# A change to a kernel

A Trainium2 kernel in Tile for eight cores. Each change is traced through the code before it is run; then its result is given, and at the end why.

## The inputs

From the reference program:

~~~python
kernel_name = 'mk_adaln_d1_jaxref_r4_683526'
~~~

The reference program's inputs, by name, type and shape, before any split over the cores:

~~~text
L0_attn_hidden_states: bfloat16 [8, 512, 256]
L0_attn_Wq: bfloat16 [256, 256]
L0_attn_Wk_down: bfloat16 [64, 256]
L0_attn_Wv_down: bfloat16 [64, 256]
L0_attn_q_to_latent: bfloat16 [16, 16, 64]
L0_attn_v_up: bfloat16 [16, 64, 16]
L0_attn_Wout: bfloat16 [256, 256]
L0_ffn_gate_w: bfloat16 [16, 256]
L0_ffn_up_w: bfloat16 [16, 1024, 256]
L0_ffn_up_b: bfloat16 [16, 1024]
L0_ffn_gw: bfloat16 [16, 1024, 256]
L0_ffn_gb: bfloat16 [16, 1024]
L0_ffn_down_w: bfloat16 [16, 256, 1024]
L0_ffn_down_b: bfloat16 [16, 256]
L0_ffn_sh_gate_w: bfloat16 [512, 256]
L0_ffn_sh_up_w: bfloat16 [512, 256]
L0_ffn_sh_down_w: bfloat16 [256, 512]
L0_c: bfloat16 [8, 256]
L0_wmod: bfloat16 [256, 1536]
~~~

## The kernel

This version passes the check below.

~~~python
import numpy as np
from concourse import mybir
import concourse.bass as bass
AF = mybir.ActivationFunctionType
ALU = mybir.AluOpType
AX = mybir.AxisListType
BF = mybir.dt.bfloat16
F16 = mybir.dt.float16
F32 = mybir.dt.float32
I32 = mybir.dt.int32
G8 = [list(range(8))]
NP = 5
GRID = [-90.0, -17.0, -8.0, -4.0, -2.0, -1.0, 0.0, 0.25, 0.5, 0.75, 1.0, 1.25, 1.5, 2.0, 4.0, 8.0, 17.0]
def input_shard_spec():
    c = ("core_a", "core_b", "hbm")
    return {
        "L0_attn_hidden_states": (c, None, None),
        "L0_c": (c, None),
        "L0_ffn_up_w": (c, None, None),
        "L0_ffn_up_b": (c, None),
        "L0_ffn_gw": (c, None, None),
        "L0_ffn_gb": (c, None),
        "L0_ffn_down_w": (c, None, None),
        "L0_ffn_down_b": (c, None),
    }
def _pack(cols, dt):
    off, parts, o = {}, [], 0
    for n, a in cols.items():
        off[n] = (o, a.shape[1])
        o += a.shape[1]
        parts.append(a)
    return np.ascontiguousarray(np.concatenate(parts, 1)).astype(dt), off
def _consts():
    p = np.arange(128)
    c, e, k = p // 32, (p // 16) % 2, p % 16
    e2, b2 = p // 64, p % 64
    early = {
        "me": (((p // 16) % 2) == 0).astype(float)[:, None] * 0.125,
        "mo": (((p // 16) % 2) == 1).astype(float)[:, None] * 0.125,
    }
    h = {}
    h["comb"] = ((e[:, None] == e[None]) & (k[:, None] == k[None])).astype(float)
    h["combh"] = -0.5 * h["comb"]
    h["esum"] = ((e[:, None] == e[None]) & (c[:, None] == 0)).astype(float)
    h["tri"] = ((e2[:, None] == e2[None]) & (b2[:, None] < b2[None])).astype(float)
    h["blk1"] = (e2[:, None] == e2[None]).astype(float)
    h["iota"] = np.tile(np.arange(512.0)[None], (128, 1))
    h["sid"] = np.repeat((p[:, None] + 128 * np.arange(4)[None]), 64, axis=1).astype(float)
    s4 = np.zeros((128, 32))
    for r in range(4):
        s4[r] = (np.arange(32) // 16) == (r % 2)
    h["sel4"] = s4
    h["blkb"] = (64.0 * b2)[:, None]
    f = {}
    f["pick"] = ((c[:, None] == 0) & (k[:, None] == 0) & (e[:, None] == e2[None])).astype(float)
    g = np.array(GRID)
    w = g[1:] - g[:-1]
    dlo = np.concatenate([[g[0]], g[1:16] - g[:15]])
    dst = np.concatenate([[w[0]], w[1:] - w[:-1]])
    f["tab"] = np.stack([dlo[k], dst[k]], 1)
    f["thr0"] = g[k][:, None]
    f["kv"] = (k / 16.0)[:, None]
    f["stepv"] = np.tile(np.array([1.0 / 16**n for n in range(1, NP)])[None], (128, 1))
    return _pack(early, np.float32), _pack(h, np.float16), _pack(f, np.float32)
def kernel(tc, ins, outs):
    nc = tc.nc
    V, S, P, T = nc.vector, nc.scalar, nc.gpsimd, nc.tensor
    I = {k.replace("L0_attn_", "").replace("L0_ffn_", "").replace("L0_", ""): v for k, v in ins.items()}
    out = outs[0]
    (etab, eoff), (htab, hoff), (ftab, foff) = _consts()
    edram = nc.inline_tensor(etab)
    hdr = nc.inline_tensor(htab)
    fdr = nc.inline_tensor(ftab)
    pid = nc.gpsimd.partition_id()
    with (
        tc.sbuf_pool(name="w", bufs=1) as W,
        tc.sbuf_pool(name="wk", bufs=2) as K2,
        tc.sbuf_pool(name="ex", bufs=4) as EX,
        tc.sbuf_pool(name="gx", bufs=8) as GX,
        tc.psum_pool(name="big", bufs=2) as PB,
        tc.psum_pool(name="sm", bufs=2) as PA,
        tc.psum_pool(name="cx", bufs=2) as PC,
        tc.tile_pool(name="dr", bufs=1, space=bass.MemoryType.DRAM) as DR,
    ):
        def big(dt=F32):
            return PB.tile([128, 2, 512], F32, name="big")
        def tp():
            return PA.tile([128, 1024], BF, name="tp", tag="sm")
        def acc(shape, name="acc"):
            return PA.tile(shape, F32, name=name, tag="sm")
        npair = [0]
        def pair():
            npair[0] += 1
            if npair[0] % 3:
                b = big()
                return b[:, 0, :], b[:, 1, :]
            a0 = PC.tile([128, 512], F32, name="cxa", tag="cx")
            a1 = PC.tile([128, 512], F32, name="cxb", tag="cx")
            return a0[:], a1[:]
        cT2 = W.tile([2, 128], BF, name="cT2")
        x = W.tile([128, 4, 256], BF, name="x")
        wmA = W.tile([128, 2, 512], BF, name="wmA")
        wmB = W.tile([128, 2, 1024], BF, name="wmB")
        wqT = W.tile([128, 2, 256], BF, name="wqT")
        wkvT = W.tile([128, 2, 128], BF, name="wkvT")
        ql = W.tile([128, 2, 64], BF, name="ql")
        vu = W.tile([128, 16, 16], BF, name="vu")
        woT = W.tile([128, 2, 256], BF, name="woT")
        gwb = W.tile([128, 2, 16], BF, name="gwb")
        gw2n = W.tile([2, 256], BF, name="gw2n")
        biT = W.tile([128, 2, 16], BF, name="biT")
        ctE = W.tile([128, etab.shape[1]], F32, name="ctE")
        ctH = W.tile([128, htab.shape[1]], F16, name="ctH")
        ctF = W.tile([128, ftab.shape[1]], F32, name="ctF")
        hs = I["hidden_states"][0].rearrange("(a p) d -> p a d", p=128)
        wmd = I["wmod"].rearrange("(k p) j -> p k j", p=128)
        nc.scalar.dma_start(out=cT2[:], in_=I["c"].rearrange("o (k p) -> (o k) p", p=128))
        nc.sync.dma_start(out=x[:], in_=hs)
        nc.scalar.dma_start(out=wmA[:], in_=wmd[:, :, 0:512])
        nc.sync.dma_start_transpose(wkvT[:, :, 0:64], I["Wk_down"][:, :])
        nc.sync.dma_start_transpose(wkvT[:, :, 64:128], I["Wv_down"][:, :])
        nc.sync.dma_start_transpose(wqT[:], I["Wq"][:, :])
        nc.scalar.dma_start(out=ql[:], in_=I["q_to_latent"].rearrange("h d l -> (h d) l").rearrange("(k p) l -> p k l", p=128))
        nc.scalar.dma_start(out=ctE[:], in_=edram[:])
        nc.scalar.dma_start(out=vu[64:128], in_=I["v_up"].rearrange("h l d -> l h d"))
        nc.scalar.dma_start(out=wmB[:], in_=wmd[:, :, 512:1536])
        nc.gpsimd.dma_start(out=gw2n[:], in_=I["gate_w"][bass.ds(pid * 2, 2), :])
        nc.sync.dma_start_transpose(woT[:], I["Wout"][:, :])
        nc.sync.dma_start_transpose(gwb[:], I["gate_w"][:, :])
        def cf(n):
            if n in eoff:
                o, wd = eoff[n]
                return ctE[:, o:o + wd]
            o, wd = foff[n]
            return ctF[:, o:o + wd]
        def ch(n):
            o, wd = hoff[n]
            return ctH[:, o:o + wd]
        upT = [W.tile([128, 2, 1024], BF, name=f"upT{e}") for e in range(2)]
        gnT = [W.tile([128, 2, 1024], BF, name=f"gnT{e}") for e in range(2)]
        dnT = [W.tile([128, 8, 256], BF, name=f"dnT{e}") for e in range(2)]
        sgT = W.tile([128, 2, 512], BF, name="sgT")
        suT = W.tile([128, 2, 512], BF, name="suT")
        sdT = W.tile([128, 4, 256], BF, name="sdT")
        nc.sync.dma_start_transpose(sgT[:], I["sh_gate_w"][:, :])
        nc.sync.dma_start_transpose(suT[:], I["sh_up_w"][:, :])
        nc.sync.dma_start_transpose(sdT[:], I["sh_down_w"][:, :])
        nc.sync.dma_start_transpose(biT[:, 0:1, :], I["up_b"].rearrange("e (f p) -> (e f) p", p=128))
        nc.sync.dma_start_transpose(biT[:, 1:2, :], I["gb"].rearrange("e (f p) -> (e f) p", p=128))
        for e in range(2):
            nc.sync.dma_start_transpose(gnT[e][:], I["gw"][e])
            nc.sync.dma_start_transpose(upT[e][:], I["up_w"][e])
            nc.sync.dma_start_transpose(dnT[e][:], I["down_w"][e])
        dbr = W.tile([1, 512], BF, name="dbr")
        nc.sync.dma_start(out=dbr[:], in_=I["down_b"].rearrange("(o e) d -> o (e d)", o=1))
        nc.sync.dma_start(out=ctH[:], in_=hdr[:])
        nc.sync.dma_start(out=ctF[:], in_=fdr[:])
        dd = DR.tile([4096, 256], BF, name="dd")
        zt = W.tile([128, 2048], BF, name="zt", tag="sh0")
        P.memset(zt[:], 0.0)
        for i in range(4):
            nc.sync.dma_start(out=dd[i * 1024:(i + 1) * 1024, :].rearrange("(p a) d -> p (a d)", p=128), in_=zt[:])
        idb = W.tile([128, 128], BF, name="idb")
        idf = W.tile([128, 128], F32, name="idf")
        P.memset(idb[:], 0.0)
        P.affine_select(out=idb[:], in_=idb[:], pattern=[[-1, 128]], compare_op=ALU.not_equal, fill=1.0, base=0, channel_multiplier=1)
        P.tensor_copy(idf[:], idb[:])
        ones = W.tile([1, 128], BF, name="ones")
        V.memset(ones[:], 1.0)
        mhalf = W.tile([128, 4], F32, name="mhalf")
        V.memset(mhalf[:], -0.5)
        S.activation(W.tile([1, 1], F32, name="warm")[:], mhalf[0:1, 0:1], AF.Exp)
        tpc = tp()
        T.transpose(tpc[:, 0:2], cT2[:], idb[0:2, 0:2])
        cf32 = W.tile([128, 2], F32, name="cf32")
        V.tensor_copy(cf32[:], tpc[:, 0:2])
        ce = W.tile([128, 2], F32, name="ce")
        S.activation(ce[:], cf32[:], AF.Exp, scale=-1.0)
        V.tensor_scalar(ce[:], ce[:], 1.0, None, op0=ALU.add)
        V.reciprocal(ce[:], ce[:])
        scf = W.tile([128, 2], F32, name="scf")
        V.tensor_tensor(scf[:], cf32[:], ce[:], op=ALU.mult)
        scT = W.tile([128, 2, 2], BF, name="scT")
        V.tensor_copy(scT[:, :, 0], scf[:])
        V.tensor_tensor(scT[:, :, 1], scf[:], scT[:, :, 0], op=ALU.subtract)
        mod = W.tile([128, 12], F32, name="mod")
        modp = W.tile([128, 12], F32, name="modp")
        def modcols(lo, n, src):
            pm = acc([128, 12, 2])
            for j in range(n):
                for k in range(2):
                    T.matmul(pm[:, j, :], lhsT=src[:, k, j * 128:(j + 1) * 128], rhs=scT[:, k, :], start=(k == 0), stop=(k == 1))
            V.reduce_sum(mod[:, lo:lo + n], pm[:, 0:n, :], axis=AX.X)
            V.tensor_scalar(modp[:, lo:lo + n], mod[:, lo:lo + n], 1.0, None, op0=ALU.add)
        modcols(0, 4, wmA)
        def guard(dst, src, tmp):
            P.tensor_scalar(tmp, src, 0.0, 2.0, op0=ALU.is_ge, op1=ALU.mult)
            P.tensor_scalar(tmp, tmp, 1.0, None, op0=ALU.subtract)
            P.tensor_tensor(dst, src, tmp, op=ALU.mult)
            P.tensor_scalar(dst, dst, 0.25, None, op0=ALU.max)
            P.tensor_tensor(dst, dst, tmp, op=ALU.mult)
        gaB = W.tile([128, 256], F32, name="gaB")
        gaG = W.tile([128, 256], F32, name="gaG")
        sbB = W.tile([128, 256], F32, name="sbB")
        cbB = W.tile([128, 256], F32, name="cbB")
        gbB = W.tile([128, 256], F32, name="gbB")
        gbt = W.tile([128, 256], F32, name="gbt")
        gbG = W.tile([128, 256], F32, name="gbG")
        scB = W.tile([128, 2, 2, 128], BF, name="scB")
        def late_mod():
            modcols(6, 4, wmB[:, :, 256:768])
            V.tensor_copy(scB[:], scT[:].unsqueeze(3).to_broadcast([128, 2, 2, 128]))
            for lo, dst in ((0, gaB), (256, sbB), (512, cbB), (768, gbB)):
                pb_ = acc([128, 256])
                for i in range(4):
                    T.matmul(pb_[:], lhsT=scB[:, i // 2, i % 2, :], rhs=wmB[:, i // 2, lo:lo + 256], start=(i == 0), stop=(i == 3))
                if dst is cbB:
                    V.tensor_scalar(dst[:], pb_[:], 1.0, None, op0=ALU.add)
                else:
                    V.tensor_copy(dst[:], pb_[:])
            guard(gaG[:], gaB[:], gbt[:])
            P.tensor_tensor(wog[:], woT[:], gaG[:].unsqueeze(1).to_broadcast([128, 2, 256]), op=ALU.mult)
            guard(gbG[:], gbB[:], gbt[:])
            P.tensor_tensor(sdg[:], sdT[:], gbG[:].unsqueeze(1).to_broadcast([128, 4, 256]), op=ALU.mult)
        def ln_stats(src, n, mv):
            for a in range(n):
                st = K2.tile([128, 6], F32, name="st")
                V.bn_stats(st[:], src(a))
                V.bn_aggr(mv[:, a, :], st[:])
            rs = K2.tile([128, 4], F32, name="rs")
            V.tensor_scalar(rs[:, 0:n], mv[:, 0:n, 1], 1e-5, None, op0=ALU.add)
            P.tensor_tensor(rs[:, 0:n], rs[:, 0:n], mhalf[:, 0:n], op=ALU.pow)
            return rs
        mv1 = W.tile([128, 4, 2], F32, name="mv1")
        rs1 = ln_stats(lambda a: x[:, a, :], 4, mv1)
        xn = W.tile([128, 4, 256], BF, name="xn")
        for a in range(4):
            V.tensor_scalar(xn[:, a, :], x[:, a, :], mv1[:, a, 0:1], rs1[:, a:a + 1], op0=ALU.subtract, op1=ALU.mult)
        hT = W.tile([128, 2, 512], BF, name="hT")
        tph = tp()
        for k in range(2):
            for a in range(4):
                T.transpose(tph[:, k * 512 + a * 128:k * 512 + (a + 1) * 128], xn[:, a, k * 128:(k + 1) * 128], idb[:])
        for k in range(2):
            V.tensor_scalar(hT[:, k, :], tph[:, k * 512:(k + 1) * 512], modp[:, 2 + k:3 + k], mod[:, k:k + 1], op0=ALU.mult, op1=ALU.add)
        def transposed(dst, blocks, eng=None):
            t_ = tp()
            o = 0
            for b in blocks:
                rows, w_ = b.shape[0], b.shape[1]
                T.transpose(t_[0:w_, o:o + rows], b, idb[0:rows, 0:rows])
                o += rows
            n = blocks[0].shape[1]
            src = t_[0:n, 0:o]
            (eng or V).tensor_copy(dst, src)
        qlT = W.tile([64, 256], BF, name="qlT")
        transposed(qlT[:], [ql[:, k, :] for k in range(2)])
        lkv = W.tile([128, 512], BF, name="lkv")
        pl = acc([128, 512])
        for k in range(2):
            T.matmul(pl[:], lhsT=wkvT[:, k, :], rhs=hT[:, k, :], start=(k == 0), stop=(k == 1))
        V.tensor_copy(lkv[:], pl[:])
        QT = W.tile([128, 2, 512], BF, name="QT")
        pq = big()
        for oc in range(2):
            for k in range(2):
                T.matmul(pq[:, oc, :], lhsT=wqT[:, k, oc * 128:(oc + 1) * 128], rhs=hT[:, k, :], start=(k == 0), stop=(k == 1))
        S.copy(QT[:], pq[:])
        KT = [W.tile([128, 2, 512], BF, name=f"KT{i}") for i in range(2)]
        pk = big()
        for oc in range(2):
            T.matmul(pk[:, oc, :], lhsT=qlT[:, oc * 128:(oc + 1) * 128], rhs=lkv[0:64, :], start=True, stop=True)
        V.tensor_scalar(KT[0][:], pk[:], cf("me"), None, op0=ALU.mult)
        S.activation(KT[1][:], pk[:], AF.Copy, scale=cf("mo"))
        Va = W.tile([128, 4, 16, 17], BF, name="Va")
        P.memset(Va[:, :, :, 16:17], 1.0)
        pv = big()
        for i in range(4):
            T.matmul(pv[:, i // 2, (i % 2) * 256:(i % 2 + 1) * 256], lhsT=lkv[64:128, i * 128:(i + 1) * 128], rhs=vu[64:128].rearrange("p h d -> p (h d)"), start=True, stop=True)
        V.tensor_copy(Va[:, :, :, 0:16], pv[:].rearrange("p b (i h d) -> p (b i) h d", i=2, h=16))
        wog = W.tile([128, 2, 256], BF, name="wog")
        sdg = W.tile([128, 4, 256], BF, name="sdg")
        gwT = W.tile([128, 2, 16], F32, name="gwT")
        gw2T = W.tile([128, 2, 2], BF, name="gw2T")
        bif = W.tile([128, 2, 16], F32, name="bif")
        def late_small():
            V.tensor_copy(gwT[:], gwb[:])
            V.tensor_copy(bif[:], biT[:])
            transposed(gw2T[:].rearrange("p a b -> p (a b)"), [gw2n[:, k * 128:(k + 1) * 128] for k in range(2)])
        fill = [late_mod, late_small]
        x2 = W.tile([128, 4, 256], F32, name="x2")
        h2T = W.tile([128, 2, 512], BF, name="h2T")
        h2n = W.tile([128, 4, 256], BF, name="h2n")
        zz = W.tile([16, 2, 512], BF, name="zz")
        units = []
        for j in range(4):
            if j >= 2:
                us = [[[(oc, 2 * m, par)], [(oc, 2 * m + 1, par)]] for oc in range(2) for m in range(2) for par in range(2)]
            elif j == 1:
                us = [[[(oc, 2 * m + b, par) for par in range(2)] for b in range(2)] for oc in range(2) for m in range(2)]
            else:
                us = [[[(oc, 2 * m + b, par) for oc in range(2) for par in range(2)] for b in range(2)] for m in range(2)]
            units += [(j, u, n == len(us) - 1) for n, u in enumerate(us)]
        def logits(j, u):
            nh = len(u[0])
            pb = big()
            for hh in range(nh):
                for i in range(j + 1):
                    for b in range(2):
                        oc, g, par = u[b][hh]
                        o = (hh * (j + 1) + i) * 128
                        T.matmul(pb[:, b, o:o + 128], lhsT=KT[par][32 * g:32 * g + 32, oc, i * 128:(i + 1) * 128],
                                 rhs=QT[32 * g:32 * g + 32, oc, j * 128:(j + 1) * 128], start=True, stop=True)
            wd = nh * (j + 1) * 128
            eT = EX.tile([128, 2, 512], BF, name="eT")
            S.activation(eT[:, :, 0:wd], pb[:, :, 0:wd], AF.Exp)
            for b in range(2):
                ev = eT[:, b, 0:wd].rearrange("p (h i t) -> p h i t", h=nh, i=j + 1)
                P.affine_select(out=ev[:, :, j, :], in_=ev[:, :, j, :], pattern=[[0, nh], [1, 128]], compare_op=ALU.is_ge,
                                fill=0.0, base=0, channel_multiplier=-1)
            return eT
        def context(j, u, eT, pc):
            nh = len(u[0])
            for b in range(2):
                for hh in range(nh):
                    oc, g, par = u[b][hh]
                    h = 8 * oc + 2 * g + par
                    for i in range(j + 1):
                        o = (hh * (j + 1) + i) * 128
                        T.matmul(pc[:, h, :], lhsT=eT[:, b, o:o + 128], rhs=Va[:, i, h, :], start=(i == 0), stop=(i == j))
        def post(j, pc):
            rec = K2.tile([128, 16], F32, name="rec")
            V.reciprocal(rec[:], pc[:, :, 16])
            hd = K2.tile([128, 16, 16], BF, name="hd")
            V.tensor_tensor(hd[:], pc[:, :, 0:16], rec[:].unsqueeze(2).to_broadcast([128, 16, 16]), op=ALU.mult)
            hdT = K2.tile([128, 2, 128], BF, name="hdT")
            hv = hd[:].rearrange("p h d -> p (h d)")
            transposed(hdT[:].rearrange("p a b -> p (a b)"), [hv[:, oc * 128:(oc + 1) * 128] for oc in range(2)])
            po = acc([128, 256])
            for oc in range(2):
                T.matmul(po[:], lhsT=hdT[:, oc, :], rhs=wog[:, oc, :], start=(oc == 0), stop=(oc == 1))
            V.tensor_tensor(x2[:, j, :], po[:], x[:, j, :], op=ALU.add)
            mvj = K2.tile([128, 1, 2], F32, name="mvj")
            rs2 = ln_stats(lambda a: x2[:, j, :], 1, mvj)
            xn2 = K2.tile([128, 256], F32, name="xn2")
            V.tensor_scalar(xn2[:], x2[:, j, :], mvj[:, 0, 0:1], rs2[:, 0:1], op0=ALU.subtract, op1=ALU.mult)
            t2 = acc([128, 256])
            for k in range(2):
                T.transpose(t2[:, k * 128:(k + 1) * 128], xn2[:, k * 128:(k + 1) * 128], idf[:])
            h2f = K2.tile([128, 2, 128], F32, name="h2f")
            for k in range(2):
                V.tensor_scalar(h2f[:, k, :], t2[:, k * 128:(k + 1) * 128], modp[:, 8 + k:9 + k], mod[:, 6 + k:7 + k], op0=ALU.mult, op1=ALU.add)
            pz = acc([16, 128])
            for k in range(2):
                T.matmul(pz[:], lhsT=gwT[:, k, :], rhs=h2f[:, k, :], start=(k == 0), stop=(k == 1))
            zf = K2.tile([16, 128], F32, name="zf")
            V.tensor_scalar(zf[:], pz[:], 17.0, -90.0, op0=ALU.min, op1=ALU.max)
            V.tensor_copy(zz[:, 0, j * 128:(j + 1) * 128], zf[:])
            V.tensor_tensor(zz[:, 1, j * 128:(j + 1) * 128], zf[:], zz[:, 0, j * 128:(j + 1) * 128], op=ALU.subtract)
            tm = K2.tile([128, 256], F32, name="tm")
            P.tensor_tensor(tm[:], xn2[:], cbB[:], op=ALU.mult)
            P.tensor_tensor(h2n[:, j, :], tm[:], sbB[:], op=ALU.add)
            P.tensor_copy(h2T[:, :, j * 128:(j + 1) * 128], h2f[:])
        AHEAD = 2
        pend, pcs, donej = [], {}, []
        def drain_one():
            j, u, last, eT = pend.pop(0)
            if j not in pcs:
                pcs[j] = PC.tile([128, 16, 17], F32, name="pcx", tag="cx")
            context(j, u, eT, pcs[j])
            if last:
                donej.append(j)
        for n, (j, u, last) in enumerate(units):
            eT = logits(j, u)
            pend.append((j, u, last, eT))
            if len(pend) > AHEAD:
                drain_one()
            if fill:
                fill.pop(0)()
            if donej:
                jj = donej.pop(0)
                post(jj, pcs[jj])
        while pend:
            drain_one()
        while fill:
            fill.pop(0)()
        while donej:
            jj = donej.pop(0)
            post(jj, pcs[jj])
        zr = W.tile([4, 8, 512], BF, name="zr")
        zb = [W.tile([128, 64], BF, name=f"zb{v}") for v in range(2)]
        hdram = DR.tile([4096, 256], BF, name="hdram")
        with tc.collective(replica_groups=G8, shared_outs=[zr[:], zb[0][:], zb[1][:], hdram[:]], sems=4) as cc:
            s0, s1, s3, s2 = cc.sems
            i0 = cc.remote_dma_broadcast_einops(zr[:], zz[:], remote_sem=s0, rearrange="R (S e) v t -> S (v e) R t")
            i1 = cc.remote_dma_broadcast_einops(zb[0][:], zz[:, 0, :], remote_sem=s1, rearrange="R (S e) (i j) -> S (e R i) j", sizes={"i": 8})
            i3 = cc.remote_dma_broadcast_einops(zb[1][:], zz[:, 1, :], remote_sem=s3, rearrange="R (S e) (i j) -> S (e R i) j", sizes={"i": 8})
            i2 = cc.remote_dma_broadcast_einops(hdram[:].rearrange("(r a p) d -> r a p d", r=8, a=4), h2n[:], remote_sem=s2, repeat="R p a d -> S R a p d")
            cc.wait_inc(s0, i0, acquire=[zr[:]])
            cc.wait_inc(s1, i1, acquire=[zb[0][:]])
            cc.wait_inc(s3, i3, acquire=[zb[1][:]])
            cc.wait_inc(s2, i2, acquire=[hdram[:]])
        bs = W.tile([128, 4, 256], F32, name="bs")
        act = W.tile([128, 4, 512], BF, name="act_s")
        for f in range(4):
            pg_, pu_ = pair()
            for k in range(2):
                T.matmul(pg_, lhsT=sgT[:, k, f * 128:(f + 1) * 128], rhs=h2T[:, k, :], start=(k == 0), stop=(k == 1))
            for k in range(2):
                T.matmul(pu_, lhsT=suT[:, k, f * 128:(f + 1) * 128], rhs=h2T[:, k, :], start=(k == 0), stop=(k == 1))
            sg = K2.tile([128, 512], BF, name="sg")
            S.activation(sg[:], pg_, AF.Silu)
            V.tensor_tensor(act[:, f, :], pu_, sg[:], op=ALU.mult)
        for a in range(4):
            pd = acc([128, 256])
            for f in range(4):
                T.matmul(pd[:], lhsT=act[:, f, a * 128:(a + 1) * 128], rhs=sdg[:, f, :], start=(f == 0), stop=(f == 3))
            V.tensor_tensor(bs[:, a, :], pd[:], x2[:, a, :], op=ALU.add)
        sel4 = W.tile([4, 32], BF, name="sel4")
        P.tensor_copy(sel4[:], ch("sel4")[0:4, :])
        ps = big()
        for hf in range(2):
            for c in range(4):
                T.matmul(ps[32 * c:32 * c + 32, hf, :], lhsT=sel4[:], rhs=zr[:, 2 * c + hf, :], start=True, stop=True, tile_position=(0, 32 * c))
        thr = W.tile([128, NP + 1], F32, name="thr")
        lo = W.tile([128, NP + 1], F32, name="lo")
        stp = W.tile([128, NP + 1], F32, name="stp")
        base = W.tile([128, NP + 1], F32, name="base")
        tcur = cf("thr0")
        j1 = W.tile([128, 512], BF, name="j1")
        j2 = W.tile([128, 512], BF, name="j2")
        for n in range(NP):
            cnt = K2.tile([128, 2], F16, name="cnt")
            V.tensor_scalar(j1[:], ps[:, 0, :], tcur, None, op0=ALU.is_ge, op1=ALU.add, accum_out=cnt[:, 0:1])
            with nc.allow_low_precision(reason="sums of 512 signs are exact in fp16"):
                S.activation(j2[:], ps[:, 1, :], AF.Sign, bias=tcur, scale=-1.0, accum_out=cnt[:, 1:2])
            pt = acc([128, 2])
            T.matmul(pt[:, 0:1], lhsT=ch("comb"), rhs=cnt[:, 0:1], start=True, stop=False)
            T.matmul(pt[:, 0:1], lhsT=ch("combh"), rhs=cnt[:, 1:2], start=False, stop=True)
            wv = K2.tile([128, 2], F16, name="wv")
            pj = acc([128, 2])
            if n == 0:
                V.scalar_tensor_tensor(wv[:], pt[:, 0:1].to_broadcast([128, 2]), -512.0, cf("tab"), op0=ALU.is_ge, op1=ALU.mult)
                T.matmul(pj[:], lhsT=ch("esum"), rhs=wv[:], start=True, stop=True)
                V.tensor_copy(lo[:, 0:1], pj[:, 0:1])
                V.tensor_copy(stp[:, 0:1], pj[:, 1:2])
                V.scalar_tensor_tensor(thr[:, 1:2], stp[:, 0:1], cf("kv"), lo[:, 0:1], op0=ALU.mult, op1=ALU.add)
                V.tensor_scalar(stp[:, 1:NP], cf("stepv"), stp[:, 0:1], None, op0=ALU.mult)
                V.tensor_tensor(base[:, 0:1], lo[:, 0:1], stp[:, 1:2], op=ALU.subtract)
                V.scalar_tensor_tensor(base[:, 1:2], stp[:, 1:2], cf("kv"), base[:, 0:1], op0=ALU.mult, op1=ALU.add)
            else:
                V.tensor_scalar(wv[:, 0:1], pt[:, 0:1], -512.0, None, op0=ALU.is_ge)
                T.matmul(pj[:, 0:1], lhsT=ch("esum"), rhs=wv[:, 0:1], start=True, stop=True)
                if n < NP - 1:
                    V.scalar_tensor_tensor(thr[:, n + 1:n + 2], pj[:, 0:1], stp[:, n:n + 1], base[:, 1:2], op0=ALU.mult, op1=ALU.add)
                V.scalar_tensor_tensor(lo[:, n:n + 1], pj[:, 0:1], stp[:, n:n + 1], base[:, 0:1], op0=ALU.mult, op1=ALU.add)
                if n < NP - 1:
                    V.tensor_tensor(base[:, 0:1], lo[:, n:n + 1], stp[:, n + 1:n + 2], op=ALU.subtract)
                    V.scalar_tensor_tensor(base[:, 1:2], stp[:, n + 1:n + 2], cf("kv"), base[:, 0:1], op0=ALU.mult, op1=ALU.add)
            tcur = thr[:, n + 1:n + 2]
        ed = W.tile([128, 2], F32, name="ed")
        V.tensor_copy(ed[:, 0:1], lo[:, NP - 1:NP])
        V.tensor_tensor(ed[:, 1:2], lo[:, NP - 1:NP], stp[:, NP - 1:NP], op=ALU.add)
        pe = acc([128, 2])
        T.matmul(pe[:], lhsT=cf("pick"), rhs=ed[:], start=True, stop=True)
        tlh = W.tile([128, 2], F32, name="tlh")
        V.tensor_copy(tlh[:], pe[:])
        zs = W.tile([128, 64], F32, name="zs")
        V.tensor_tensor(zs[:], zb[0][:], zb[1][:], op=ALU.add)
        m1 = W.tile([128, 64], BF, name="m1")
        m2 = W.tile([128, 64], BF, name="m2")
        tot = W.tile([128, 2], F16, name="tot")
        V.tensor_scalar(m1[:], zs[:], tlh[:, 1:2], None, op0=ALU.is_ge, op1=ALU.add, accum_out=tot[:, 0:1])
        V.tensor_scalar(m2[:], zs[:], tlh[:, 0:1], None, op0=ALU.is_ge, op1=ALU.add, accum_out=tot[:, 1:2])
        pof = acc([128, 4])
        T.matmul(pof[:, 0:2], lhsT=ch("tri"), rhs=tot[:], start=True, stop=True)
        T.matmul(pof[:, 2:4], lhsT=ch("blk1"), rhs=tot[:], start=True, stop=True)
        of = W.tile([128, 4], F32, name="of")
        V.tensor_copy(of[:], pof[:])
        need = W.tile([128, 1], F32, name="need")
        V.tensor_scalar(need[:], of[:, 2:3], -1.0, 512.0, op0=ALU.mult, op1=ALU.add)
        c1 = W.tile([128, 64], F32, name="c1")
        c2 = W.tile([128, 64], F32, name="c2")
        zero64 = W.tile([128, 64], BF, name="zero64")
        V.memset(zero64[:], 0.0)
        V.tensor_tensor_scan(c1[:], m1[:], zero64[:], of[:, 0:1], op0=ALU.add, op1=ALU.add)
        V.tensor_tensor_scan(c2[:], m2[:], zero64[:], of[:, 1:2], op0=ALU.add, op1=ALU.add)
        V.tensor_tensor(c2[:], c2[:], c1[:], op=ALU.subtract)
        pay = W.tile([128, 66], F16, name="pay")
        V.scalar_tensor_tensor(pay[:, 0:64], c2[:], need[:], c1[:], op0=ALU.min, op1=ALU.add)
        V.tensor_copy(pay[:, 64:65], ch("blkb"))
        V.memset(pay[:, 65:66], 0.0)
        cex = W.tile([128, 2], F32, name="cex")
        V.tensor_tensor(cex[:, 0:1], of[:, 1:2], of[:, 0:1], op=ALU.subtract)
        V.scalar_tensor_tensor(cex[:, 0:1], cex[:, 0:1], need[:], of[:, 0:1], op0=ALU.min, op1=ALU.add)
        V.tensor_copy(cex[:, 1:2], pay[:, 63:64])
        ge = W.tile([128, 512], F16, name="ge")
        V.tensor_scalar(ge[:], ch("iota"), cex[:, 1:2], None, op0=ALU.is_ge)
        oh = W.tile([128, 512], F16, name="oh")
        V.scalar_tensor_tensor(oh[:], ch("iota"), cex[:, 0:1], ge[:], op0=ALU.is_ge, op1=ALU.subtract)
        idx = [W.tile([128, 4], I32, name=f"idx{e}") for e in range(2)]
        for e in range(2):
            pg = acc([128, 4, 66])
            for q in range(4):
                T.matmul(pg[:, q, :], lhsT=oh[64 * e:64 * e + 64, q * 128:(q + 1) * 128], rhs=pay[64 * e:64 * e + 64, :], start=True, stop=True)
            le = K2.tile([128, 4, 64], BF, name="le")
            V.tensor_tensor(le[:], pg[:, :, 0:64], ch("sid").rearrange("p (q j) -> p q j", q=4), op=ALU.is_le)
            ct = K2.tile([128, 4], F32, name="ct")
            V.reduce_sum(ct[:], le[:], axis=AX.X)
            V.tensor_tensor(idx[e][:], ct[:], pg[:, :, 64], op=ALU.add)
        IOA = bass.IndirectOffsetOnAxis
        U32 = mybir.dt.uint32
        xgs = []
        for e in range(2):
            for q in range(4):
                xg = GX.tile([128, 256], BF, name="xg")
                P.indirect_dma_start(out=xg[:], out_offset=None, in_=hdram[:], in_offset=IOA(ap=idx[e][:, q:q + 1].bitcast(U32), axis=0))
                xgs.append(xg)
        xgT = [W.tile([128, 2, 512], BF, name=f"xgT{e}") for e in range(2)]
        sc = [W.tile([128, 4], F32, name=f"sc{e}") for e in range(2)]
        ac = [W.tile([128, 8, 512], BF, name=f"ac{e}") for e in range(2)]
        def gate_up(e):
            psc = acc([128, 4])
            for q in range(4):
                xg = xgs[4 * e + q]
                t_ = tp()
                for k in range(2):
                    T.transpose(t_[:, k * 128:(k + 1) * 128], xg[:, k * 128:(k + 1) * 128], idb[:])
                V.tensor_copy(xgT[e][:, :, q * 128:(q + 1) * 128], t_[:, 0:256].rearrange("p (k t) -> p k t", k=2))
            for q in range(4):
                for k in range(2):
                    T.matmul(psc[:, q:q + 1], lhsT=xgT[e][:, k, q * 128:(q + 1) * 128], rhs=gw2T[:, k, e:e + 1], start=(k == 0), stop=(k == 1))
            S.activation(sc[e][:], psc[:], AF.Tanh, scale=0.5)
            V.tensor_scalar(sc[e][:], sc[e][:], 0.5, 0.5, op0=ALU.mult, op1=ALU.add)
            for f in range(8):
                pg_, pu_ = pair()
                for k in range(2):
                    T.matmul(pg_, lhsT=gnT[e][:, k, f * 128:(f + 1) * 128], rhs=xgT[e][:, k, :], start=(k == 0), stop=(k == 1))
                for k in range(2):
                    T.matmul(pu_, lhsT=upT[e][:, k, f * 128:(f + 1) * 128], rhs=xgT[e][:, k, :], start=(k == 0), stop=(k == 1))
                sg = K2.tile([128, 512], BF, name="sg")
                S.activation(sg[:], pg_, AF.Silu, bias=bif[:, 1, e * 8 + f:e * 8 + f + 1])
                V.scalar_tensor_tensor(ac[e][:, f, :], pu_, bif[:, 0, e * 8 + f:e * 8 + f + 1], sg[:], op0=ALU.add, op1=ALU.mult)
        def down(e):
            for q in range(4):
                pd = acc([128, 256])
                for f in range(8):
                    T.matmul(pd[:], lhsT=ac[e][:, f, q * 128:(q + 1) * 128], rhs=dnT[e][:, f, :], start=(f == 0), stop=False)
                T.matmul(pd[:], lhsT=ones[:], rhs=dbr[:, e * 256:(e + 1) * 256], start=False, stop=True)
                eo = EX.tile([128, 256], BF, name="eo")
                V.tensor_scalar(eo[:], pd[:], sc[e][:, q:q + 1], None, op0=ALU.mult)
                sct = P.indirect_dma_start(out=dd[:], out_offset=IOA(ap=idx[e][:, q:q + 1].bitcast(U32), axis=0), in_=eo[:], in_offset=None,
                                           compute_op=ALU.add, oob_is_err=True)
                tc.add_to_no_dep_group(f"scatter{e}", sct.ins)
        gate_up(0)
        gate_up(1)
        down(0)
        down(1)
        ddv = dd[:].rearrange("(s a p) d -> s a p d", s=8, a=4)
        rc = [W.tile([128, 8, 256], BF, name=f"rc{a}", tag=f"sh{a}") for a in range(4)]
        with tc.collective(replica_groups=G8, shared_outs=[r[:] for r in rc], sems=4) as cc:
            inc = [cc.remote_dma_broadcast_einops(rc[a][:], ddv[:, a], remote_sem=cc.sems[a], rearrange="R S p d -> S p R d") for a in range(4)]
            for a in range(4):
                cc.wait_inc(cc.sems[a], inc[a], acquire=[rc[a][:]])
        fin = [W.tile([128, 8, 256], BF, name=f"fin{a}", tag=f"fin{a}") for a in range(4)]
        y = W.tile([128, 4, 256], BF, name="y")
        for a in range(4):
            pr = acc([128, 256])
            for r in range(8):
                T.matmul(pr[:], lhsT=idb[:], rhs=rc[a][:, r, :], start=(r == 0), stop=(r == 7))
            tmp = K2.tile([128, 256], F32, name="tmp")
            V.tensor_tensor(tmp[:], pr[:], gbG[:], op=ALU.mult)
            V.tensor_tensor(y[:, a, :], tmp[:], bs[:, a, :], op=ALU.add)
        with tc.collective(replica_groups=G8, shared_outs=[f[:] for f in fin], sems=4) as cc:
            inc = [cc.remote_dma_broadcast_einops(fin[a][:], y[:, a, :], remote_sem=cc.sems[a], repeat="R p d -> S p R d") for a in range(4)]
            for a in range(4):
                cc.wait_inc(cc.sems[a], inc[a], acquire=[fin[a][:]])
        for a in range(4):
            nc.sync.dma_start(out=out[:, a * 128:(a + 1) * 128, :].rearrange("b p d -> p b d"), in_=fin[a][:])
~~~

## The check

Each version is built for the chip and then run in the instruction-level simulator with its race detector on. The run must end, and the outputs must be finite and agree with the reference within bounds. A version can fail by a data race, a semaphore race, a deadlock, NaN or inf, wrong values, a read of memory that it has not written, or a refusal by the build. The simulator fills memory that was never written with NaN and refuses most reads of bytes that still belong to an earlier tile. Tile gives a tile its slot at its first write; tiles of one tag take their slots in the order in which the code first writes them, while other ready work may be reordered; a deadlock over slots is found when the kernel is built.

## Change 1, to the kernel above

~~~diff
--- before.py
+++ after.py
@@ -1,6 +1,7 @@
 import numpy as np
 from concourse import mybir
 import concourse.bass as bass
+from concourse.libnrt import CoreAddress, get_dma_mask_from_physical, logical_to_physical_core_id
 AF = mybir.ActivationFunctionType
 ALU = mybir.AluOpType
 AX = mybir.AxisListType
@@ -193,35 +194,33 @@
             V.reduce_sum(mod[:, lo:lo + n], pm[:, 0:n, :], axis=AX.X)
             V.tensor_scalar(modp[:, lo:lo + n], mod[:, lo:lo + n], 1.0, None, op0=ALU.add)
         modcols(0, 4, wmA)
-        def guard(dst, src, tmp):
-            P.tensor_scalar(tmp, src, 0.0, 2.0, op0=ALU.is_ge, op1=ALU.mult)
-            P.tensor_scalar(tmp, tmp, 1.0, None, op0=ALU.subtract)
-            P.tensor_tensor(dst, src, tmp, op=ALU.mult)
-            P.tensor_scalar(dst, dst, 0.25, None, op0=ALU.max)
-            P.tensor_tensor(dst, dst, tmp, op=ALU.mult)
-        gaB = W.tile([128, 256], F32, name="gaB")
+        def guard4(dst, src, half):
+            V.tensor_scalar(half, src, 0.0, 0.5, op0=ALU.is_ge, op1=ALU.subtract)
+            V.tensor_tensor(dst, src, half, op=ALU.mult)
+            V.scalar_tensor_tensor(dst, dst, 0.125, half, op0=ALU.max, op1=ALU.mult)
         gaG = W.tile([128, 256], F32, name="gaG")
         sbB = W.tile([128, 256], F32, name="sbB")
         cbB = W.tile([128, 256], F32, name="cbB")
-        gbB = W.tile([128, 256], F32, name="gbB")
-        gbt = W.tile([128, 256], F32, name="gbt")
         gbG = W.tile([128, 256], F32, name="gbG")
         scB = W.tile([128, 2, 2, 128], BF, name="scB")
         def late_mod():
             modcols(6, 4, wmB[:, :, 256:768])
             V.tensor_copy(scB[:], scT[:].unsqueeze(3).to_broadcast([128, 2, 2, 128]))
-            for lo, dst in ((0, gaB), (256, sbB), (512, cbB), (768, gbB)):
+            for lo, dst in ((0, gaG), (256, sbB), (512, cbB), (768, gbG)):
                 pb_ = acc([128, 256])
                 for i in range(4):
                     T.matmul(pb_[:], lhsT=scB[:, i // 2, i % 2, :], rhs=wmB[:, i // 2, lo:lo + 256], start=(i == 0), stop=(i == 3))
                 if dst is cbB:
-                    V.tensor_scalar(dst[:], pb_[:], 1.0, None, op0=ALU.add)
+                    S.activation(dst[:], pb_[:], AF.Copy, bias=1.0)
+                elif dst is sbB:
+                    S.copy(dst[:], pb_[:])
                 else:
-                    V.tensor_copy(dst[:], pb_[:])
-            guard(gaG[:], gaB[:], gbt[:])
-            P.tensor_tensor(wog[:], woT[:], gaG[:].unsqueeze(1).to_broadcast([128, 2, 256]), op=ALU.mult)
-            guard(gbG[:], gbB[:], gbt[:])
-            P.tensor_tensor(sdg[:], sdT[:], gbG[:].unsqueeze(1).to_broadcast([128, 4, 256]), op=ALU.mult)
+                    gbt = K2.tile([128, 256], F32, name="gbt")
+                    guard4(dst[:], pb_[:], gbt[:])
+                if dst is gaG:
+                    V.scalar_tensor_tensor(wog[:], woT[:], 4.0, gaG[:].unsqueeze(1).to_broadcast([128, 2, 256]), op0=ALU.mult, op1=ALU.mult)
+        def late_sdg():
+            V.scalar_tensor_tensor(sdg[:], sdT[:], 4.0, gbG[:].unsqueeze(1).to_broadcast([128, 4, 256]), op0=ALU.mult, op1=ALU.mult)
         def ln_stats(src, n, mv):
             for a in range(n):
                 st = K2.tile([128, 6], F32, name="st")
@@ -277,7 +276,7 @@
         pv = big()
         for i in range(4):
             T.matmul(pv[:, i // 2, (i % 2) * 256:(i % 2 + 1) * 256], lhsT=lkv[64:128, i * 128:(i + 1) * 128], rhs=vu[64:128].rearrange("p h d -> p (h d)"), start=True, stop=True)
-        V.tensor_copy(Va[:, :, :, 0:16], pv[:].rearrange("p b (i h d) -> p (b i) h d", i=2, h=16))
+        vacp = V.tensor_copy(Va[:, :, :, 0:16], pv[:].rearrange("p b (i h d) -> p (b i) h d", i=2, h=16))
         wog = W.tile([128, 2, 256], BF, name="wog")
         sdg = W.tile([128, 4, 256], BF, name="sdg")
         gwT = W.tile([128, 2, 16], F32, name="gwT")
@@ -287,7 +286,12 @@
             V.tensor_copy(gwT[:], gwb[:])
             V.tensor_copy(bif[:], biT[:])
             transposed(gw2T[:].rearrange("p a b -> p (a b)"), [gw2n[:, k * 128:(k + 1) * 128] for k in range(2)])
-        fill = [late_mod, late_small]
+        def behind(fn):
+            def go():
+                with tc.issue_after(vacp.ins):
+                    fn()
+            return go
+        fill = [behind(late_mod), behind(late_small), behind(late_sdg)]
         x2 = W.tile([128, 4, 256], F32, name="x2")
         h2T = W.tile([128, 2, 512], BF, name="h2T")
         h2n = W.tile([128, 4, 256], BF, name="h2n")
@@ -400,22 +404,6 @@
             cc.wait_inc(s1, i1, acquire=[zb[0][:]])
             cc.wait_inc(s3, i3, acquire=[zb[1][:]])
             cc.wait_inc(s2, i2, acquire=[hdram[:]])
-        bs = W.tile([128, 4, 256], F32, name="bs")
-        act = W.tile([128, 4, 512], BF, name="act_s")
-        for f in range(4):
-            pg_, pu_ = pair()
-            for k in range(2):
-                T.matmul(pg_, lhsT=sgT[:, k, f * 128:(f + 1) * 128], rhs=h2T[:, k, :], start=(k == 0), stop=(k == 1))
-            for k in range(2):
-                T.matmul(pu_, lhsT=suT[:, k, f * 128:(f + 1) * 128], rhs=h2T[:, k, :], start=(k == 0), stop=(k == 1))
-            sg = K2.tile([128, 512], BF, name="sg")
-            S.activation(sg[:], pg_, AF.Silu)
-            V.tensor_tensor(act[:, f, :], pu_, sg[:], op=ALU.mult)
-        for a in range(4):
-            pd = acc([128, 256])
-            for f in range(4):
-                T.matmul(pd[:], lhsT=act[:, f, a * 128:(a + 1) * 128], rhs=sdg[:, f, :], start=(f == 0), stop=(f == 3))
-            V.tensor_tensor(bs[:, a, :], pd[:], x2[:, a, :], op=ALU.add)
         sel4 = W.tile([4, 32], BF, name="sel4")
         P.tensor_copy(sel4[:], ch("sel4")[0:4, :])
         ps = big()
@@ -516,6 +504,22 @@
                 xg = GX.tile([128, 256], BF, name="xg")
                 P.indirect_dma_start(out=xg[:], out_offset=None, in_=hdram[:], in_offset=IOA(ap=idx[e][:, q:q + 1].bitcast(U32), axis=0))
                 xgs.append(xg)
+        bs = W.tile([128, 4, 256], F32, name="bs")
+        act = W.tile([128, 4, 512], BF, name="act_s")
+        for f in range(4):
+            pg_, pu_ = pair()
+            for k in range(2):
+                T.matmul(pg_, lhsT=sgT[:, k, f * 128:(f + 1) * 128], rhs=h2T[:, k, :], start=(k == 0), stop=(k == 1))
+            for k in range(2):
+                T.matmul(pu_, lhsT=suT[:, k, f * 128:(f + 1) * 128], rhs=h2T[:, k, :], start=(k == 0), stop=(k == 1))
+            sg = K2.tile([128, 512], BF, name="sg")
+            S.activation(sg[:], pg_, AF.Silu)
+            V.tensor_tensor(act[:, f, :], pu_, sg[:], op=ALU.mult)
+        for a in range(4):
+            pd = acc([128, 256])
+            for f in range(4):
+                T.matmul(pd[:], lhsT=act[:, f, a * 128:(a + 1) * 128], rhs=sdg[:, f, :], start=(f == 0), stop=(f == 3))
+            V.tensor_tensor(bs[:, a, :], pd[:], x2[:, a, :], op=ALU.add)
         xgT = [W.tile([128, 2, 512], BF, name=f"xgT{e}") for e in range(2)]
         sc = [W.tile([128, 4], F32, name=f"sc{e}") for e in range(2)]
         ac = [W.tile([128, 8, 512], BF, name=f"ac{e}") for e in range(2)]
@@ -542,6 +546,7 @@
                 S.activation(sg[:], pg_, AF.Silu, bias=bif[:, 1, e * 8 + f:e * 8 + f + 1])
                 V.scalar_tensor_tensor(ac[e][:, f, :], pu_, bif[:, 0, e * 8 + f:e * 8 + f + 1], sg[:], op0=ALU.add, op1=ALU.mult)
         def down(e):
+            sc_prev = []
             for q in range(4):
                 pd = acc([128, 256])
                 for f in range(8):
@@ -551,7 +556,9 @@
                 V.tensor_scalar(eo[:], pd[:], sc[e][:, q:q + 1], None, op0=ALU.mult)
                 sct = P.indirect_dma_start(out=dd[:], out_offset=IOA(ap=idx[e][:, q:q + 1].bitcast(U32), axis=0), in_=eo[:], in_offset=None,
                                            compute_op=ALU.add, oob_is_err=True)
-                tc.add_to_no_dep_group(f"scatter{e}", sct.ins)
+                for p_ in sc_prev:
+                    tc.declare_no_dep(sct.ins, p_, reason="distinct rows")
+                sc_prev.append(sct.ins)
         gate_up(0)
         gate_up(1)
         down(0)
@@ -563,17 +570,28 @@
             for a in range(4):
                 cc.wait_inc(cc.sems[a], inc[a], acquire=[rc[a][:]])
         fin = [W.tile([128, 8, 256], BF, name=f"fin{a}", tag=f"fin{a}") for a in range(4)]
+        for a in range(4):
+            P.memset(fin[a][:], 0.0)
         y = W.tile([128, 4, 256], BF, name="y")
         for a in range(4):
             pr = acc([128, 256])
             for r in range(8):
                 T.matmul(pr[:], lhsT=idb[:], rhs=rc[a][:, r, :], start=(r == 0), stop=(r == 7))
             tmp = K2.tile([128, 256], F32, name="tmp")
-            V.tensor_tensor(tmp[:], pr[:], gbG[:], op=ALU.mult)
+            V.scalar_tensor_tensor(tmp[:], pr[:], 4.0, gbG[:], op0=ALU.mult, op1=ALU.mult)
             V.tensor_tensor(y[:, a, :], tmp[:], bs[:, a, :], op=ALU.add)
         with tc.collective(replica_groups=G8, shared_outs=[f[:] for f in fin], sems=4) as cc:
-            inc = [cc.remote_dma_broadcast_einops(fin[a][:], y[:, a, :], remote_sem=cc.sems[a], repeat="R p d -> S p R d") for a in range(4)]
-            for a in range(4):
-                cc.wait_inc(cc.sems[a], inc[a], acquire=[fin[a][:]])
+            for arm in tc.SwitchCoreId([mybir.EngineType.Pool]):
+                rank = arm.logical % 8
+                first = arm.logical - rank
+                dst = logical_to_physical_core_id(first, arm.node_id_4)
+                to = CoreAddress.from_physical(dst)
+                mask = get_dma_mask_from_physical(int(arm) % 128, dst)
+                for a in range(4):
+                    cc.remote_dma(fin[a][:, rank, :], y[:, a, :], remote_sem=cc.sems[a], pid=to.pnc, routing_id=to.rid, dma_engine_mask=mask)
+                if rank == 0:
+                    total = sum(get_dma_mask_from_physical(logical_to_physical_core_id(first + r, arm.node_id_4), dst).bit_count() for r in range(8))
+                    for a in range(4):
+                        cc.wait_inc(cc.sems[a], total, acquire=[fin[a][:]])
         for a in range(4):
             nc.sync.dma_start(out=out[:, a * 128:(a + 1) * 128, :].rearrange("b p d -> p b d"), in_=fin[a][:])
~~~

### Trace

1. The diff, in order.
 - Import: three names from `concourse.libnrt`.
 - `guard` on Pool becomes `guard4` on Vector. `gaB`, `gbB` and the single `gbt` go, and `gbt` moves into `K2`.
 - `late_mod`: guards read `pb_` in PSUM; `sbB` and `cbB` are evacuated by Scalar; `wog` is made inside the loop; `sdg` moves to `late_sdg`.
 - `vacp` names the `Va` copy, and `fill` has three entries under `tc.issue_after(vacp.ins)`.
 - The shared expert (`bs`, `act`, tags big, cx, sm, `sg`) moves behind the gathers.
 - `down`: the scatter group becomes pairwise `declare_no_dep`.
 - `fin` gets a Pool memset; the last multiply gains 4.0; the last broadcast becomes a send to rank 0 only, inside `SwitchCoreId`.

2. Does `guard4` give the old value up to a factor of 4? For src = 0.6: half = 1 - 0.5 = 0.5, dst = 0.3, max with 0.125 is 0.3, times 0.5 is 0.15; times 4 is 0.6. For src = -0.1: half = -0.5, dst = 0.05, raised to 0.125, times -0.5 is -0.0625; times 4 is -0.25. For src = 0: 0.125 * 0.5 * 4 = 0.25. The old guard gives 0.6, -0.25 and 0.25. All agree.

3. Do all readers carry the 4? `gaG` is read only for `wog`, with scalar 4.0. `gbG` is read for `sdg`, with 4.0, and in the last loop: `V.scalar_tensor_tensor(tmp[:], pr[:], 4.0, gbG[:], ...)`. No other reader is left, so the scale is complete.

4. Operand legality. `V.tensor_tensor(dst, src, half, ...)` has one PSUM input and one SBUF input, and the Trainium skill's PSUM page allows Vector at most one tensor input from PSUM. `pr` with `gbG` is the same shape of case. The old Pool guard read SBUF copies; the new one reads PSUM, but on Vector. The Scalar copies read `pb_` in PSUM and write SBUF fp32, with `bias=1.0` an immediate, which that engine takes. All legal.

5. Are `wog` and `sdg` ready under their names before use? Both are Python locals bound before the unit loop, and `fill` runs inside it. Units of j = 0 are n = 0 and 1. At n = 0 `late_mod` runs, at n = 1 `late_small`, at n = 2 `late_sdg` after unit 0 is drained. At n = 3 unit 1 is drained, `last` holds, and `post(0)` reads `wog`. `sdg` is read much later. Writers precede readers in code, so Tile orders them.

6. Can the `issue_after` edges close a cycle? They run from fill instructions on Vector to `vacp`. `vacp` needs `pv`, whose matmuls need `lkv` and `vu`; none of these needs a fill result. `pv` is a big tile, the fills use sm. `late_sdg` on Vector waits for the `sdT` transpose DMA on sync, and that DMA waits for no Vector fill. Vector may stall there, but it is released.

7. The sm slots in `late_mod`: `pm`, then four `pb_`, two slots. The first `pb_` is freed after the guard's second instruction, which is the last to read `src`; the third step reads only `dst` and `half`. `gbt` has two K2 slots for two uses. Nothing holds a slot against a later need.

8. The moved shared expert and the big tag. Order is now `ps`, then pairs 1, 2 (big), 3 (cx), 4 (big). `ps` takes one slot until the last Sign read in the n loop; pair 1 takes the other; pair 2 needs one of the two to be released. Do the readers of `ps` need anything from the shared expert? Their chain is `ps`, `cnt`, `pt`, `pj`, `thr`, with pt and pj in sm, all coded before `pd`. So `ps` is released, and no slot cycle forms. The pair counter sequence is unchanged: 4, then 8 and 8. `bs`, `act` and `sdg` are read after their writes.

9. Scatters. For e = 0: q = 0 has no predecessor, q = 1 declares against 0, q = 2 against 0 and 1, q = 3 against 0 to 2. That covers the six pairs of the old group. Are rows distinct within one expert? `idx[e]` names the 512 selected tokens, one per rank slot, so yes. The Trainium skill's DMA page warns that an accumulate beside another access to the same bytes can lose a write; distinct rows meet that. Across experts rows can repeat, and no declaration lifts the dependency between e = 0 and e = 1. Whether Tile keeps all four e = 0 scatters as predecessors is not printed; that is a residual.

10. `fin` memset against arrivals. Pool writes `fin[a]` whole, then the collective opens with `fin` in `shared_outs`. Could a peer write land before rank 0's memset? The ready signals of a collective hold the senders until the shared outputs are ready, as the earlier collectives do for `rc`, whose tag also has an earlier tenant `zt`. The memset is coded before it, so it is inside that dependency.

11. The send. For a = 0, rank 3: `fin[0][:, 3, :]` is [128, 256], `y[:, 0, :]` is [128, 256], both BF. Ranks 0 to 7 write disjoint columns of rank 0's `fin`. Semaphore `cc.sems[a]`: only on rank 0 does it rise, by the eight senders' engine counts; `total` sums the same mask function's bit counts over the same eight senders and dst. Each a has its own semaphore, so no wait can be met by another a's increments. If the increment is one per engine in the mask, the wait passes exactly at the end.

12. Ranks 1 to 7 run no wait, since no increment reaches them. Their `fin` holds zeros from the memset and the sync DMA stores zeros to their `out`. It is initialised and finite. Rank 0 stores all eight slices, which is the whole result. Is the output of every core compared? The comparison line is left out; the memset shows an intention that only rank 0 counts.

13. The store on rank 0 reads `fin` after a block whose arm has `acquire=[fin[a][:]]`; the switch block is coded before the DMA, so the read follows it.

14. Weighing. No certain fault appears on the printed lines. The riskiest new access is rank 0's read of `fin[a]`, closed by `cc.wait_inc(cc.sems[a], total, acquire=[fin[a][:]])`. Remaining doubts: zeros on seven cores if all outputs are compared (wrong values), then the builder's treatment of waits inside one arm, then the scatter bookkeeping. The forecast is a pass with moderate confidence.

Verdict before the run: it passes the check (chance of passing: 66 in 100).

### Result

The version failed with a data race.

~~~text
concourse.bass_interp.WorkerRaceCondition: Worker process crashed during simulation: 3 (exit code 1), 7 (exit code 1), 8 (exit code 1)
Worker 3 raised bass_rust.RaceCondition: Single-core race (core 2)
READ(dd_174) without proper synchronization with prior op WRITE(dd_174) that updates DMASW3_88 to 32, but this READ only waited on DMASW3_88 >= 16. Both are SDMA packets (numbered per (queue, engine) ring, over the whole run, in the order their producers registered them): prior is packet #11 on SWDGE queue 0 (qPoolDynamic) engine 0; current is packet #13 on SWDGE queue 0 (qPoolDynamic) engine 11: different SDMA engines of one queue, and nothing but a waited semaphore orders packets across engines. Remedy: wait the earlier DMA's semaphore before issuing the later one, or keep every packet of on [cut]
Prior Instruction I-1430 :  PL DMACopy wait:S[DVE_88]>=187 out=[dt.bfloat16@dd_174_set:[[256, 4096], [1, 256]]] in=[dt.bfloat16@eo_1426_set:[[256, 128], [1, 256]], dt.uint32@idx0_1080_set+2:[[4, 128], [1, 1]], R[Pool_last_index_1428]] queue=qPoolDynamic mode=Copy oob_is_err=True cce_op=AluOpType.add single_packet=False ant_dge_precooked=False  update:S[DMASW3_88]+=16 layer=timed_kernel
Current Instruction I-1475 :  PL DMACopy wait:S[DVE_88]>=190 out=[dt.bfloat16@dd_174_set:[[256, 4096], [1, 256]]] in=[dt.bfloat16@eo_1471_set:[[256, 128], [1, 256]], dt.uint32@idx1_1081_set+1:[[4, 128], [1, 1]], R[Pool_last_index_1473]] queue=qPoolDynamic mode=Copy oob_is_err=True cce_op=AluOpType.add single_packet=False ant_dge_precooked=False  update:S[DMASW5_88]+=16 layer=timed_kernel
Prior Instruction Traceback:
File "kernel.py", line 564, in kernel
~~~

## Trying a fix

The message pairs two accumulating scatters into `dd`. Prior I-1430 uses `idx0` at +2, so expert 0, q = 2, and raises DMASW3_88 to 32. Current I-1475 uses `idx1` at +1, so expert 1, q = 1, and reads `dd` with only DMASW3_88 >= 16 awaited. Their packets are on engines 0 and 11, which nothing else orders. The two experts can name the same row, and `declare_no_dep` never lifts this pair. The change replaced the group by pairwise declarations: expert 0's q = 3 likely takes the place of q = 2 as the tracked writer of `dd`, and expert 1's q = 1 waives its pair with q = 0 of expert 1, so q = 1 of expert 1 inherits no wait on q = 2 of expert 0. Step 9 left that as a residual. A repair can keep all four earlier scatters as predecessors; `add_to_no_dep_group` did so in the passing version, and no other printed place uses the pairwise form.

~~~diff
--- before.py
+++ after.py
@@ -547,5 +547,4 @@
                 V.scalar_tensor_tensor(ac[e][:, f, :], pu_, bif[:, 0, e * 8 + f:e * 8 + f + 1], sg[:], op0=ALU.add, op1=ALU.mult)
         def down(e):
-            sc_prev = []
             for q in range(4):
                 pd = acc([128, 256])
@@ -557,7 +556,5 @@
                 sct = P.indirect_dma_start(out=dd[:], out_offset=IOA(ap=idx[e][:, q:q + 1].bitcast(U32), axis=0), in_=eo[:], in_offset=None,
                                            compute_op=ALU.add, oob_is_err=True)
-                for p_ in sc_prev:
-                    tc.declare_no_dep(sct.ins, p_, reason="distinct rows")
-                sc_prev.append(sct.ins)
+                tc.add_to_no_dep_group(f"scatter{e}", sct.ins)
         gate_up(0)
         gate_up(1)
~~~

The group named by expert leaves the four scatters of one expert free, while every scatter of expert 1 must follow all four of expert 0, as in the version that passed. No tile or byte is added. What remains is what the race may have hidden: the sends to rank 0 inside the switch, the engine counts in `total`, and the zeros stored by seven cores. None shows a certain fault, so a pass is more likely than not. Chance of passing: 77 in 100.

The patched version passed the check.

The pass confirms that restoring `tc.add_to_no_dep_group` removes the race, and shows none behind it; it was not run on a chip. The patch cures the fault: overlap within each expert stays, and the pairwise waivers, a part of the change, are given up. That q = 3 of expert 0 takes over as tracked writer is a guess at how Tile keeps its edges, marked likely; the run does not test it. The message names q = 1 of expert 1, which also waives its pair with q = 0 of expert 1, so the edge may have been lost through that waiver instead. No other place needs mending.

## Why change 1 failed

The deciding rule comes from the message and from the Trainium skill's DMA page: only a waited semaphore orders packets across engines, and an accumulate that overlaps another write of the same bytes can lose an addition. A token chosen by both experts is such a row, so a chip can lose sums. Before the change, the group kept expert 0 ordered ahead of every member of expert 1's group, while members of one group stayed free of each other.

The trace in hindsight. Step 9 went wrong. It wrote "no declaration lifts the dependency between e = 0 and e = 1", then left "Whether Tile keeps all four e = 0 scatters as predecessors" as a residual, and step 14 ranked it last. It counted the six pairs within one expert and assumed that cutting a pair is the same as membership of a group.

The printed code gave the cue. Every scatter names `dd[:]` whole, so the ordering across experts may rest on a chain through a neighbour in the same expert, and those are the edges that the loop over `sc_prev` cuts. Following q = 1 of e = 1 back to q = 2 of e = 0, and asking which surviving wait orders them, was the missing test. The step did see that rows can repeat across experts.

A smaller slip in step 10: only `rc[0]` shares its tag `sh0` with `zt`, not `rc` as a whole. Steps 11 and 12 slip as well, without bearing on the result: the store comes after the join of the arms, so on every core it waits for the largest count that any arm announced, and the join makes up that count on ranks 1 to 7, which therefore do have a wait. The doubt about zeros on seven cores was unfounded: the patched version keeps those lines and passes.

To carry over. When a no-dependency group is replaced by pairwise waivers among writes into one tile, take each member of the second batch and check that an order after every member of the first batch that can touch the same bytes survives without passing through a waived pair.
